# A change to a kernel

A Trainium2 kernel in raw Bass. Each change is traced through the code before it is run; then its result is given, and at the end why.

## The inputs

From the reference program:

~~~python
kernel_name = 'mk_dlrm_tower_d1_rec_r8_2dd2ba'
~~~

The reference program's inputs, by name, type and shape:

~~~text
dense_ctx: float32 [512, 16]
ids: int32 [512, 32]
tbl_0: float32 [1000, 16]
tbl_1: float32 [1250, 16]
tbl_2: float32 [125000, 16]
tbl_3: float32 [1000, 16]
tbl_4: float32 [1000, 16]
tbl_5: float32 [1000, 16]
tbl_6: float32 [1000, 16]
tbl_7: float32 [125000, 16]
tbl_8: float32 [1000, 16]
tbl_9: float32 [12500, 16]
tbl_10: float32 [12500, 16]
tbl_11: float32 [12500, 16]
tbl_12: float32 [1000, 16]
tbl_13: float32 [1000, 16]
tbl_14: float32 [1250, 16]
tbl_15: float32 [125000, 16]
tbl_16: float32 [1250, 16]
tbl_17: float32 [1250, 16]
tbl_18: float32 [1000, 16]
tbl_19: float32 [12500, 16]
tbl_20: float32 [125000, 16]
tbl_21: float32 [12500, 16]
tbl_22: float32 [1250, 16]
tbl_23: float32 [125000, 16]
tbl_24: float32 [125000, 16]
tbl_25: float32 [125000, 16]
tbl_26: float32 [1000, 16]
tbl_27: float32 [1000, 16]
tbl_28: float32 [1250, 16]
tbl_29: float32 [1000, 16]
tbl_30: float32 [1000, 16]
tbl_31: float32 [1250, 16]
W_top1: float32 [208, 512]
b_top1: float32 [512]
W_top2: float32 [512, 256]
b_top2: float32 [256]
W_top3: float32 [256, 1]
L0_rec_W0: float32 [32, 32, 64]
L0_rec_W1: float32 [32, 64, 64]
L0_rec_W2: float32 [32, 64, 64]
~~~

## The kernel

This version passes the check below. Parts that the changes do not touch are left out, as marked.

~~~python
from contextlib import ExitStack
import concourse.bass as bass
from concourse import mybir
B, M, D, K = 512, 32, 16, 64
P = 128
NCH = B // P
GRP = 512
PAIR = 2 * GRP
COLS = P * D
NT0 = M // 2 // 4 + 1
NQ = NT0 - 1
NT = M * K // P
# ... lines 13 to 25 stand in the diff
        self.x0, self.split, self.turn = x0, split, turn
# ... lines 27 to 33 stand in the diff
                if self.by_pool(ph, t):
# ... lines 35 to 41 stand in the diff
        return self.vector[ph, t] + (not self.by_pool(ph, t))
    def pool_after(self, ph, t):
# ... lines 44 to 80 stand in the diff
    ALU, ACT, AX = mybir.AluOpType, mybir.ActivationFunctionType, mybir.AxisListType
    ctx = ExitStack()
    with ctx:
        def sb(name, shape, dt=f32):
            return ctx.enter_context(nc.sbuf_tensor(name, shape, dt))
        def ps(name, shape, dt=f32):
            return ctx.enter_context(nc.psum_tensor(name, shape, dt))
        def sem(name):
            return ctx.enter_context(nc.semaphore(name))
        x0_dram = nc.dram_tensor("x0_dram", (NCH, 2, M, PAIR), f32, kind="Internal").ap()
        x0b = sb("x0b", [P, 2, NT, PAIR])
        w1_sb = sb("w1_sb", [P, NT, K])
        w2_sb = sb("w2_sb", [P, NT, K])
        w0_sb = sb("w0_sb", [P, NT0, K])
# ... lines 95 to 101 stand in the diff
        x0_t = sb("x0_t", [P, 2, COLS // P // 4 * K])
        ident_f = sb("ident_f", [P, P])
        x_pool = sb("x_pool", [P, 2, PAIR])
        z_v = sb("z_v", [P, RING_V, PAIR])
        z_g = sb("z_g", [P, RING_G, PAIR])
        z_a = sb("z_a", [P, RING_A, PAIR])
# ... lines 108 to 113 stand in the diff
        rows_first = z_a[:, 0, 0:M * D].rearrange("p (h j d) -> p h j d", h=2, d=D)
        base_sb = z_g[:, 1, 0:M].bitcast(i32)
        base_first_sb = z_g[:, 1, M:M + M // 2].bitcast(i32)
        early = x0b[:, 1, :, :].rearrange("p t c -> p (t c)")
        w0_all = early[0:M, 0:M * K]
        w0_all_t = early[0:M, M * K:2 * M * K]
# ... lines 120 to 137 stand in the diff
        part0_done, rest1_done, part1_done = sem("part0_done"), sem("rest1_done"), sem("part1_done")
        split_done = sem("split_done")
        turn_done, parts_t_done = sem("turn_done"), sem("parts_t_done")
        x0_turned, x0_copied, ident_done = sem("x0_turned"), sem("x0_copied"), sem("ident_done")
        x0_stored = [sem(f"x0_stored_{p}") for p in range(2)]
        x0b_in = [[sem(f"x0b_in_{p}_{g}") for g in range(NG)] for p in range(2)]
        q_ready = sem("q_ready")
        z_v_made, z_g_made, z_a_made = sem("z_v_made"), sem("z_g_made"), sem("z_a_made")
        z_v_free, z_g_free, z_a_free = sem("z_v_free"), sem("z_g_free"), sem("z_a_free")
        x_ps_done = [sem(f"x_ps_done_{p}") for p in range(2)]
        acts_out = [sem(f"acts_out_{p}") for p in range(2)]
        acts_free = [sem(f"acts_free_{p}") for p in range(2)]
        gathered_first = [sem(f"gathered_first_{i}") for i in range(3)]
        ids_first_ready, ids_all_ready = sem("ids_first_ready"), sem("ids_all_ready")
        top_b_in = sem("top_b_in")
        shifted_a, shifted_v = sem("shifted_a"), sem("shifted_v")
        split_first = [sem(f"split_first_{p}") for p in range(2)]
        turn_first = [sem(f"turn_first_{p}") for p in range(2)]
# ... lines 156 to 168 stand in the diff
            return rows_first[p * K:(p + 1) * K, h, js, :].rearrange("p j d -> p d j")
        def layer0_z(n, first):
            return z_v[:, n % RING_V, :] if first else z_a[:, n % RING_A, :]
        def all_gathered(c):
            return 16 * M * c
# ... lines 174 to 179 left out
        def _(sp):
            def load(c, p, g):
                for first, (lo, hi) in BANDS:
# ... lines 183 to 199 stand in the diff
                    .then_inc(ids_in, 16)
# ... lines 201 to 277 stand in the diff
            act.dma_start(w0_sb[:, 0:NT0 - 1, :], w0_mh.rearrange("(t p) k -> p t k", p=P)).then_inc(w0_in, 16)
            act.dma_start(w0_add, w0_hm.rearrange("(t p) k -> p t k", p=P)).then_inc(w0_in, 16)
# ... lines 280 to 303 left out
            def store_first(p):
                act.wait_ge(x0_turned, p + 1)
                act.activation(x0_t[:, p, :].rearrange("p (h k b) -> p h k b", h=2, b=K),
                               x0_first_ps(p).rearrange("p (k h b) -> p h k b", k=2, b=K), ACT.Copy)\
                    .then_inc(x0_copied, 1)
                act.wait_ge(x0_copied, p + 1)
                for h in range(2):
                    act.dma_start(x0_dram[0, p, h * M // 2:(h + 1) * M // 2, :].rearrange("m (d n) -> (m d) n", n=P),
                                  x0_t[:, p, h * P:(h + 1) * P]).then_inc(x0_stored[p], 16)
            def store_x0(c):
                for p in range(2):
                    act.wait_ge(x0_stored[p], 16 * (c + 1))
                act.wait_ge(x0_turned, c + 2)
                act.activation(x0_t[:, :, :].rearrange("p q (k b) -> p q k b", b=K),
                               q_ps[:, 0:GRP].rearrange("p (k q b) -> p q k b", q=2, b=K), ACT.Copy)\
# ... lines 319 to 357 stand in the diff
                act.wait_ge(gathered_first[step], 16 * (hi - lo))
                act.activation(rows_first[mine, 0, js, :], raw[0:K, p, js, :], ACT.Copy).then_inc(shifted_a, 1)
                act.wait_ge(shifted_a, step + 1)
                act.wait_ge(shifted_v, step + 1)
                for k, made in ((0, part0_done), (1, part1_done)):
                    if k == 1:
                        act.wait_ge(rest1_done, step + 1)
                    for h in range(2):
                        last = act.activation(first_part(k, p, h, js), rest_first(p, h, js), ACT.Copy)
                    last.then_inc(made, 1)
            for i in range(2):
                first_parts(i, 0, *STEPS[i:i + 2])
                if i == 0:
                    store_first(0)
# ... lines 372 to 428 stand in the diff
            dve.tensor_tensor(ids_first[:, :, :], ids_first[:, :, :],
                              base_first_sb.rearrange("p (o j) -> p o j", o=1).to_broadcast([P, 2, M // 2]),
# ... lines 431 to 436 stand in the diff
            dve.memset(features[K:P, 1, :], 0.0).then_inc(zero_done, 1)
            dve.wait_ge(ids_all_in, 32)
            dve.tensor_tensor(ids_all[:, :, :], ids_all[:, :, :],
                              base_sb.rearrange("p (o f) -> p o f", o=1).to_broadcast([P, NCH, M]),
                              ALU.add).then_inc(ids_all_ready, 1)
# ... lines 442 to 469 left out
            def sums(layer, p, c):
                n = 3 * c + layer
# ... lines 472 to 479 stand in the diff
                def shift():
                    dve.wait_ge(gathered_first[step], 16 * (hi - lo))
# ... lines 482 to 488 left out
                def rest2():
# ... lines 490 to 493 left out
                    if hi == M // 2:
                        last.then_inc(split_first[p], 1)
                return [shift, rest1, rest2]
            def half_x(layer, p):
                for half in range(2):
                    made = dve.tensor_scalar(x_ps[half * K:(half + 1) * K, p, GRP:PAIR], acc[K:P, p, :], 0.0,
# ... lines 500 to 506 stand in the diff
                else:
                    hooks.append((SUM_BEFORE, lambda: sums(2, 1, c - 1)))
                if not last:
                    hooks += [(count.split[0], lambda: split1(c + 4)),
                              (count.split[1], lambda: split2(c + 4).then_inc(split_done, 1))]
                for ph in count.phases:
                    layer, p = ph
                    for t in range(NT):
                        steps_at(hooks, ph, t)
                        if count.by_pool(ph, t):
                            continue
                        k = count.vector[ph, t]
                        if t == 0 and first and (layer - 1, p) in SHARED[1:]:
                            dve.wait_ge(z_v_free, RING_V + count.vector_after((layer - 1, p), NT - 1))
                            half_x(layer - 1, p)
# ... lines 522 to 529 stand in the diff
                for step in first_rests(i, 0, *STEPS[i:i + 2]):
# ... lines 531 to 542 stand in the diff
            pe.wait_ge(consts_in, 48)
            pe.wait_ge(zero_done, 2)
            ident = spread_sb[:, NT0, :]
            pe.sem_inc(z_v_free, RING_V)
            pe.sem_inc(z_g_free, RING_G)
            pe.sem_inc(z_a_free, RING_A)
            def turn_parts(c):
                pe.wait_ge(split_done, c)
                pe.wait_ge(x0_copied, c + 2)
                for d in range(D):
                    last = pe.transpose(turned[:, d * P:(d + 1) * P],
                                        parts[:, d, :, :].rearrange("p k m -> p (k m)"), ident)
                last.then_inc(turn_done, 1)
# ... lines 556 to 561 stand in the diff
                    last = pe.transpose(turned[:, col:col + K], parts[mine, d, :, :].rearrange("p k m -> p (k m)"),
                                        ident[mine, mine])
                    if d == D - 1 or p == 0 and d == D // 2 - 1:
                        last.then_inc(turn_first[p], 1)
            def spread_to(dst, j, p):
                for n in range(2):
                    cols = slice(p * PAIR + n * GRP, p * PAIR + (n + 1) * GRP)
                    last = pe.matmul(dst[:, n * GRP:(n + 1) * GRP], spread_sb[:, j, :], parts_t[:, cols],
                                     start=True, stop=True)
                return last
            def turn_x0_first(p):
# ... lines 573 to 578 left out
                last.then_inc(x0_turned, 1)
            def turn_x0(c):
                pe.wait_ge(gathered, all_gathered(c))
                for k in range(4):
# ... lines 583 to 588 stand in the diff
                                     start=start, stop=stop)
                return last
            def layer0_steps(c, p):
                def first():
                    if p == 0:
# ... lines 594 to 600 stand in the diff
                    pe.wait_ge(acts_out[p], 3 * c + 1 if p else 3 * c)
                def tile(t):
                    n = p * NT0 + t
                    pe.wait_ge(z_a_made, c * AN + n + 1)
                    if t + 2 < NT0:
# ... lines 606 to 632 stand in the diff
            for _ in range(WARM):
                pe.matmul(acc[:, 0, 0:P], ident, ident, start=True, stop=True)
            turn_x0_first(0)
# ... lines 636 to 686 stand in the diff
    import concourse.bacc as bacc
    from concourse.bass_utils import run_bass_kernel_spmd
    nc = bacc.Bacc("TRN2", target_bir_lowering=False, num_devices=1)
    arrays = {}
    def give(name, a):
        a = np.ascontiguousarray(a)
        arrays[name] = a
        return nc.dram_tensor(name, a.shape, mybir.dt.from_np(a.dtype), kind="ExternalInput").ap()
# ... lines 695 to 703 left out
    args = [
# ... lines 705 to 722 left out
        nc.dram_tensor("y", (B, 1), mybir.dt.float32, kind="ExternalOutput").ap(),
# ... lines 724 to 727 left out
~~~

## The check

Each version is built for the chip and then run in the instruction-level simulator with its race detector on. The run must end, and the outputs must be finite and agree with the reference within bounds. A version can fail by a data race, a semaphore race, a deadlock, NaN or inf, wrong values, a read of memory that it has not written, or a refusal by the build. The simulator fills memory that was never written with NaN and refuses most reads of bytes that still belong to an earlier tile. The race detector takes semaphore waits and drains, with what follows from them, as order. Queue order serves between TensorE's matmuls and transposes, except in the row-tile case below; on another engine it does not order a compute instruction's write after an earlier compute instruction's read, whatever the distance. It also counts as data races, when nothing orders them, two engines on one PSUM bank and 32-partition quadrant, reads included; two matmuls from different row tiles of one tiling mode into one bank and quadrant; and two Pool instructions in which different Q7 cores both read or both write the same 16 partitions, the cores being counted from each operand's start partition. A wait on an engine's compute instruction covers its earlier compute instructions. Most reads of SBUF or PSUM bytes last written under another tensor's name are refused, padding included.

## Change 1, to the kernel above

~~~diff
--- before.py
+++ after.py
@@ -13,13 +13,13 @@
 TG = 2
 BANDS = ((0, (M, P - M)), (NT, (0, M)), (NT, (P - M, P)))
 NG = NT // TG
-AHEAD = 2
+SPREAD_V = 6
 H1, H2 = 512, 256
 RING_V = 5
 RING_G = 2
 RING_A = 2
 class Plan:
-    def __init__(self, phases, pool_tiles, gathers, l0_pair1, x0, split, turn, l0_pair0, sums):
+    def __init__(self, before, phases, pool_tiles, gathers, l0_pair1, x0, split, turn, l0_pair0, sums):
         self.phases, self.pool_tiles = phases, pool_tiles
         self.gathers = gathers
         self.l0_pair1 = l0_pair1
@@ -27,7 +27,7 @@
         self.l0_pair0 = l0_pair0
         self.sums = sums
         self.vector, self.pool = {}, {}
-        v = g = 0
+        v, g = before.ends if before else (0, 0)
         for ph in phases:
             for t in range(NT):
                 self.vector[ph, t], self.pool[ph, t] = v, g
@@ -35,7 +35,8 @@
                     g += 1
                 else:
                     v += 1
-        self.vector_total, self.pool_total = v, g
+            assert not self.by_pool(ph, NT - 1)
+        self.ends = v, g
     def by_pool(self, ph, t):
         return t in self.pool_tiles[ph]
     def vector_after(self, ph, t):
@@ -44,37 +45,45 @@
         return self.pool[ph, t] + self.by_pool(ph, t)
 SHARED = [(0, 0), (1, 0), (1, 1)]
 WARM = 28
+GATHERS_FIRST = M
 STEPS = (0, 11, M // 2)
-GATHERS_BEFORE = (8, 7)
-BODY = Plan(phases=[(1, 0), (1, 1), (2, 0), (2, 1)],
-            pool_tiles={(1, 0): (10, 13), (1, 1): (4, 7, 10, 11), (2, 0): (0, 2, 6, 9, 11, 13), (2, 1): (7, 13)},
-            gathers={(1, 0): (11, 5), (1, 1): (1, 0, 0, 0), (2, 0): (0, 0, 0, 0, 0, 0)},
-            l0_pair1=[((1, 0), 1), ((1, 0), 2), ((1, 0), 2), ((1, 0), 7), ((1, 0), 8), ((1, 0), 8)],
-            x0=((1, 1), 4), split=[((1, 1), 13), ((1, 1), 15)], turn=((2, 0), 4),
-            l0_pair0=[((2, 1), 2), ((2, 1), 4), ((2, 1), 4), ((2, 1), 6), ((2, 1), 7), ((2, 1), 9)],
-            sums={((1, 0), 6): (0, 0), ((1, 1), 1): (0, 1), ((1, 1), 10): (1, 0), ((2, 0), 8): (1, 1), ((2, 1), 7): (2, 0)})
-FIRST = Plan(phases=[(1, 0), (2, 0), (1, 1), (2, 1)],
-             pool_tiles={(1, 0): (11,), (2, 0): (6, 9, 12, 14), (1, 1): (1, 2, 5, 7, 10, 12, 13), (2, 1): (7, 13)},
-             gathers={(1, 0): (0,), (2, 0): (10, 5, 2, 0), (1, 1): (0, 0, 0, 0, 0, 0, 0)},
-             l0_pair1=[((1, 0), 8), ((1, 0), 9), ((1, 0), 10), ((1, 0), 10), ((2, 0), 0), ((2, 0), 0)],
-             x0=((2, 0), 14), split=[((1, 1), 0), ((1, 1), 1)], turn=((1, 1), 2),
-             l0_pair0=[((1, 1), 12), ((1, 1), 14), ((2, 1), 0), ((2, 1), 0), ((2, 1), 4), ((2, 1), 4)],
-             sums={((1, 0), 8): (0, 0), ((2, 0), 9): (0, 1), ((2, 0), 4): (1, 0), ((2, 1), 11): (1, 1), ((1, 1), 4): (2, 0)})
-PAIR1_SPLIT, PAIR1_X0, PAIR1_TURN = [((1, 0), 2), ((1, 0), 3), ((1, 0), 4)], ((1, 0), 2), ((1, 0), 5)
-LAST = Plan(phases=[(1, 0), (1, 1), (2, 0), (2, 1)],
+FIRST = Plan(None, phases=[(1, 0), (2, 0), (1, 1), (2, 1)],
+             pool_tiles={(1, 0): (), (2, 0): (), (1, 1): (3, 5, 8, 10, 13), (2, 1): (2, 4, 7, 9, 12)},
+             gathers={(1, 1): (0, 0, 0, 0, 0), (2, 1): (0, 0, 0, 0, 0)},
+             l0_pair1=[((2, 0), 5), ((2, 0), 6), ((2, 0), 7), ((2, 0), 9), ((2, 0), 11), ((2, 0), 13)],
+             x0=((1, 1), 1), split=[((1, 1), 3), ((1, 1), 6)], turn=((1, 1), 9),
+             l0_pair0=[((2, 1), 0), ((2, 1), 0), ((2, 1), 0), ((2, 1), 3), ((2, 1), 5), ((2, 1), 7)],
+             sums={((2, 0), 0): (0, 0), ((2, 0), 8): (1, 0), ((1, 1), 2): (0, 1), ((1, 1), 4): (2, 0), ((2, 1), 6): (1, 1)})
+SPREAD_LATER = [(i, ((1, 0), i // 2 - 2)) for i in range(6, 2 * (NT - SPREAD_V))]
+PAIR1_X0, PAIR1_SPLIT, PAIR1_TURN = ((1, 0), 4), [((1, 0), 8), ((1, 0), 15), ((2, 0), 1)], ((2, 0), 3)
+SECOND = Plan(FIRST, phases=[(1, 0), (1, 1), (2, 0), (2, 1)],
+              pool_tiles={(1, 0): (7, 13), (1, 1): (6, 12), (2, 0): (1, 3, 6, 8, 11, 13), (2, 1): (3, 8, 13)},
+              gathers={(1, 0): (14, 5), (1, 1): (8, 5), (2, 0): (0, 0, 0, 0, 0, 0), (2, 1): (6, 6, 6)},
+              l0_pair1=[((1, 0), 1), ((1, 0), 2), ((1, 0), 2), ((1, 0), 7), ((1, 0), 8), ((1, 0), 8)],
+              x0=((2, 0), 0), split=[((2, 0), 3), ((2, 0), 6)], turn=((2, 0), 9),
+              l0_pair0=[((2, 1), 2), ((2, 1), 4), ((2, 1), 4), ((2, 1), 6), ((2, 1), 7), ((2, 1), 9)],
+              sums={((1, 0), 6): (0, 0), ((1, 1), 1): (0, 1), ((1, 1), 10): (1, 0), ((2, 0), 10): (1, 1), ((2, 1), 7): (2, 0)})
+THIRD = Plan(SECOND, phases=[(1, 0), (1, 1), (2, 0), (2, 1)],
+             pool_tiles={(1, 0): (10, 13), (1, 1): (4, 7, 10, 13), (2, 0): (1, 4, 6, 9, 11, 13), (2, 1): (4, 7, 10, 13)},
+             gathers={(1, 0): (9, 5), (1, 1): (0, 0, 0, 0), (2, 0): (0, 0, 0, 0, 0, 0), (2, 1): (0, 0, 0, 0)},
+             l0_pair1=[((1, 0), 1), ((1, 0), 2), ((1, 0), 2), ((1, 0), 7), ((1, 0), 8), ((1, 0), 8)],
+             x0=((1, 1), 15), split=[((2, 0), 3), ((2, 0), 6)], turn=((2, 0), 9),
+             l0_pair0=[((2, 1), 2), ((2, 1), 4), ((2, 1), 4), ((2, 1), 6), ((2, 1), 7), ((2, 1), 9)],
+             sums={((1, 0), 6): (0, 0), ((1, 1), 1): (0, 1), ((1, 1), 10): (1, 0), ((2, 0), 8): (1, 1), ((2, 1), 7): (2, 0)})
+LAST = Plan(THIRD, phases=[(1, 0), (1, 1), (2, 0), (2, 1)],
             pool_tiles={(1, 0): (4, 7, 12), (1, 1): (2, 5, 8, 11), (2, 0): (2, 3, 8, 11, 12), (2, 1): (3, 6, 10, 13, 14)},
-            gathers=None,
+            gathers={},
             l0_pair1=[((1, 0), 1), ((1, 0), 3), ((1, 0), 4), ((1, 0), 5), ((1, 0), 9), ((1, 0), 10)],
             x0=None, split=[], turn=None, l0_pair0=[],
-            sums={((1, 0), 6): (0, 0), ((1, 1), 3): (0, 1), ((1, 1), 8): (1, 0), ((2, 0), 15): (1, 1), ((2, 1), 11): (2, 0)})
+            sums={((1, 0), 6): (0, 0), ((1, 1), 3): (0, 1), ((1, 1), 8): (1, 0), ((2, 0), 15): (1, 1), ((2, 1), 4): (2, 0)})
+PLANS = [FIRST, SECOND, THIRD, LAST]
 SUM_BEFORE = ((1, 0), 4)
-VN, GN = BODY.vector_total, BODY.pool_total
 AN = 2 * NT0
-assert VN % RING_V == 0 and GN % RING_G == 0 and AN % RING_A == 0
-assert (FIRST.vector_total, FIRST.pool_total) == (VN, GN)
-assert FIRST.phases[3] == BODY.phases[3] and FIRST.pool_tiles[2, 1] == BODY.pool_tiles[2, 1]
-assert sum(sum(g) for g in FIRST.gathers.values()) == sum(sum(g) for g in BODY.gathers.values()) \
-    == M - sum(GATHERS_BEFORE)
+PIECES = ((0, B - P), (B - P, B - K), (B - K, B))
+PIECE_HIDDEN1 = [[((2, 0), 3), ((2, 0), 4), ((2, 0), 5), ((2, 0), 6)], [((2, 1), 8)] * 4]
+PIECE_HIDDEN2 = [[((2, 0), 8), ((2, 0), 9), ((2, 0), 10), ((2, 0), 11)], [((2, 1), 10)] * 4]
+PIECE_Y = [((2, 0), 13), ((2, 1), 12)]
+MLP_STEPS = (H1 + H2) // P + 1
 def cin_tower(nc, ids, table, base, base_first, spread, w0, w0_t, w0_diag, w0_mh, w0_hm, w1, w2, w_top1, b_top1,
               w_top2, b_top2, w_top3, dense_t, out):
     f32, bf16, i32 = mybir.dt.float32, mybir.dt.bfloat16, mybir.dt.int32
@@ -95,7 +104,6 @@
         spread_sb = sb("spread_sb", [P, NT0 + 1, P], bf16)
         ids_all = sb("ids_all", [P, NCH, M], i32)
         ids_first = sb("ids_first", [P, 2, M // 2], i32)
-        ids_sb = sb("ids_sb", [P, M], i32)
         rows = sb("rows", [P, M, D])
         parts = sb("parts", [P, D, 4, M], bf16)
         parts_t = sb("parts_t", [P, COLS], bf16)
@@ -108,6 +116,7 @@
         x3 = sb("x3", [P, PAIR])
         features = sb("features", [P, 2, B])
         wt1_b = sb("wt1_b", [P, H1])
+        wt3 = sb("wt3", [P, H2 // P])
         b1_sb = sb("b1_sb", [P, H1 // P])
         b2_sb = sb("b2_sb", [P, H2 // P])
         raw = z_g[:, 0, 0:M * D].rearrange("p (q j d) -> p q j d", q=2, d=D)
@@ -120,18 +129,21 @@
         w0_sum = early[0:M, 2 * M * K:2 * M * K + K]
         w0_twice = early[0:M, 2 * M * K + K:2 * M * K + 2 * K]
         w0_add = early[:, 2 * M * K + 2 * K:2 * M * K + 2 * K + (NT0 - 1) * K].rearrange("p (t k) -> p t k", k=K)
-        late = x0b[:, 0, :, :].rearrange("p t c -> p (t c)")
-        wt1_a = late[:, 0:H1]
-        wt2 = late[:, 3072:4096].rearrange("p (t n) -> p t n", n=H2)
-        wt3 = late[:, 4096:4098]
-        h1 = late[:, 5120:5120 + H1 // P * B].rearrange("p (t c) -> p t c", c=B)
-        h2 = late[:, 7168:7168 + H2 // P * B].rearrange("p (t c) -> p t c", c=B)
-        y_sb = late[:, 8192:8192 + P]
+        select = x0b[:, 1, NT - TG, :].bitcast(bf16).rearrange("p (t j) -> p t j", j=P)
+        wt1_a = rows[:, :, :].rearrange("p m d -> p (m d)")
+        wt2 = parts[:, :, :, :].rearrange("p d k m -> p (d k m)").bitcast(f32).rearrange("p (t n) -> p t n", n=H2)
+        h1_all = z_a[:, :, :].rearrange("p r c -> p (r c)")
+        h2_all = parts_t[:, :].bitcast(f32)
+        y_sb = x0_t[0:1, :, :].rearrange("o p n -> o (p n)")
+        def hidden(i, n, layer):
+            lo, hi = PIECES[i]
+            per = (H1, H2)[layer - 1] // P
+            return (h1_all, h2_all)[layer - 1][:, per * lo + n * (hi - lo):per * lo + (n + 1) * (hi - lo)]
         acc = ps("acc", [P, 2, GRP])
         x_ps = ps("x_ps", [P, 2, PAIR])
         q_ps = ps("q_ps", [P, PAIR])
         turned = q_ps[:, :].bitcast(bf16)
-        ids_in, ids_all_in, ids_ready = sem("ids_in"), sem("ids_all_in"), sem("ids_ready")
+        ids_in, ids_all_in = sem("ids_in"), sem("ids_all_in")
         consts_in, w0_in, w1_in, w2_in, top_in = (sem(n) for n in ("consts_in", "w0_in", "w1_in", "w2_in", "top_in"))
         zero_done, w0_step, w0_ready = sem("zero_done"), sem("w0_step"), sem("w0_ready")
         gathered = sem("gathered")
@@ -156,13 +168,28 @@
         parts_t_a = [sem(f"parts_t_a_{p}") for p in range(2)]
         parts_t_first = sem("parts_t_first")
         x_ps_half = sem("x_ps_half")
-        mlp_mm, mlp_act, y_done, y_out = sem("mlp_mm"), sem("mlp_act"), sem("y_done"), sem("y_out")
-        sp_step, pool_step = sem("sp_step"), sem("pool_step")
+        mlp_mm, mlp_act, y_out = sem("mlp_mm"), sem("mlp_act"), sem("y_out")
+        select_done, x0b_spread_v, x0b_spread_a = sem("select_done"), sem("x0b_spread_v"), sem("x0b_spread_a")
         def q_buffer(pair, j):
             return q_ps[:, :] if j % 2 == 1 else x_ps[:, pair, :]
-        first_q = [x_ps[:, 0, :], q_ps[:, :], x_ps[:, 1, :], x_ps[:, 0, :], q_ps[:, :]]
+        first_q = [x_ps[:, 0, :], q_ps[:, :], x_ps[:, 0, :], q_ps[:, :], x_ps[:, 0, :]]
+        def mlp_ps(i, n, layer):
+            lo, hi = PIECES[i]
+            if i == 0:
+                at = q_ps[:, n % 2 * GRP:n % 2 * GRP + hi - lo]
+            else:
+                col = n * (hi - lo) + (0, GRP, H1 // P * K)[layer - 1]
+                at = (x_ps[:, 0, :] if i == 1 else q_ps[:, :])[:, col:col + hi - lo]
+            return at[0:1, :] if layer == 3 else at
         def x0_first_ps(p):
-            return acc[:, 1, 0:2 * P] if p == 0 else q_ps[:, 0:2 * P]
+            return acc[:, 1, 0:2 * P]
+        def first_tile(i, by_act):
+            t, half = divmod(2 * SPREAD_V * by_act + i, 2)
+            cols = slice(half * GRP, (half + 1) * GRP)
+            made = slice(i % 2 * GRP, (i % 2 + 1) * GRP)
+            return t, half, x0b[:, 0, t, cols], q_ps[:, made] if by_act else x_ps[:, 1, made]
+        def x0b_loaded(c):
+            return 16 * len(BANDS) * (c + 1)
         def first_part(k, p, h, js):
             return parts[p * K:(p + 1) * K, :, k, h * M // 2 + js.start:h * M // 2 + js.stop]
         def rest_first(p, h, js):
@@ -183,17 +210,6 @@
                     src = x0_dram[c, p, first + TG * g:first + TG * (g + 1), :].rearrange("(o m) n -> o (m n)", o=1)
                     sp.dma_start(x0b[lo:hi, p, TG * g:TG * (g + 1), :].rearrange("p t n -> p (t n)"),
                                  src.to_broadcast([hi - lo, TG * PAIR])).then_inc(x0b_in[p][g], 16)
-            def x0_round_trip(c):
-                for p in range(2):
-                    sp.wait_ge(x0_stored[p], 16 * (c + 2))
-                    sp.sem_inc(sp_step, 1)
-                    for g in range(NG):
-                        at = (2, p), TG * g + TG - 1
-                        sp.wait_ge(z_v_made, (c - 1) * VN + max(FIRST.vector_after(*at), BODY.vector_after(*at)))
-                        sp.sem_inc(sp_step, 1)
-                        sp.wait_ge(z_g_made, (c - 1) * GN + max(FIRST.pool_after(*at), BODY.pool_after(*at)))
-                        sp.sem_inc(sp_step, 1)
-                        load(c, p, g)
             for h in range(2):
                 sp.dma_start(ids_first[h * K:(h + 1) * K, :, :],
                              ids[0:P, h * M // 2:(h + 1) * M // 2].rearrange("(q b) j -> b q j", q=2))\
@@ -201,77 +217,69 @@
             sp.dma_start(base_first_sb, base_first).then_inc(ids_in, 16)
             sp.dma_start(ids_all[:, :, :], ids.rearrange("(c p) f -> p c f", p=P)).then_inc(ids_all_in, 16)
             sp.dma_start(base_sb, base).then_inc(ids_all_in, 16)
-            sp.wait_ge(x0_stored[0], 32)
-            for i in range(2 * NG):
-                p, g = divmod(i, NG)
-                if i == NG:
-                    sp.wait_ge(x0_stored[1], 32)
-                    sp.wait_ge(w0_ready, 1)
-                if i >= AHEAD:
-                    sp.wait_ge(x0b_in[(i - AHEAD) // NG][(i - AHEAD) % NG], 16 * len(BANDS))
-                load(0, p, g)
-            with sp.Fori(0, NCH - 1) as c:
-                x0_round_trip(c + 1)
-            sp.wait_ge(z_v_made, (NCH - 1) * VN + LAST.vector_after((2, 0), NT - 1))
-            sp.wait_ge(z_g_made, (NCH - 1) * GN + LAST.pool_after((2, 0), NT - 1))
+            sp.wait_ge(w0_ready, 1)
+            sp.wait_ge(x0_stored[1], 32)
+            for g in range(NG):
+                if g == NG - 1:
+                    sp.wait_ge(x0b_spread_v, 2 * SPREAD_V)
+                    sp.wait_ge(x0b_spread_a, 2 * (NT - SPREAD_V))
+                load(0, 1, g)
+            for c in range(1, NCH):
+                used = PLANS[c - 1]
+                for p in range(2):
+                    sp.wait_ge(x0_stored[p], 16 * (c + 2))
+                    for g in range(NG):
+                        at = (2, p), TG * g + TG - 1
+                        sp.wait_ge(z_v_made, used.vector_after(*at))
+                        if used.pool_after(*at):
+                            sp.wait_ge(z_g_made, used.pool_after(*at))
+                        load(c, p, g)
+            sp.wait_ge(split_done, NCH - 1)
             sp.dma_start(wt1_a, w_top1[0:P, :]).then_inc(top_in, 16)
+            sp.wait_ge(turn_done, NCH - 1)
             sp.dma_start(wt2, w_top2.rearrange("(t p) n -> p t n", p=P)).then_inc(top_in, 16)
-            sp.dma_start(wt3, w_top3).then_inc(top_in, 16)
-            sp.wait_ge(y_done, 1)
-            sp.dma_start(out.rearrange("(c b) o -> c (o b)", b=P), y_sb[0:P:P // NCH, :]).then_inc(y_out, 16)
+            sp.dma_start(wt3[:, :], w_top3).then_inc(top_in, 16)
+            sp.wait_ge(mlp_act, MLP_STEPS * len(PIECES))
+            sp.dma_start(out.rearrange("b o -> o b"), y_sb).then_inc(y_out, 16)
             sp.wait_ge(y_out, 16)
         @block.gpsimd
         def _(pool):
-            def start_gathers(c):
-                if isinstance(c, int):
-                    pool.wait_ge(ids_all_ready, 1)
-                else:
-                    pool.wait_ge(gathered, all_gathered(c - 1))
-                pool.tensor_copy(ids_sb[:, :], ids_all[:, bass.ds(c, 1), :].rearrange("p c f -> p (c f)"))\
-                    .then_inc(ids_ready, 1)
-                pool.wait_ge(ids_ready, c)
-                pool.sem_inc(pool_step, 1)
-                if not isinstance(c, int):
+            def gather(c, f):
+                if f == 0 and c > 1:
                     pool.wait_ge(split_done, c - 1)
-                    pool.sem_inc(pool_step, 1)
-            def gather(f):
                 pool.indirect_dma_start(rows[:, f, :], None, table,
-                                        bass.IndirectOffsetOnAxis(ids_sb[:, f:f + 1], 0)).then_inc(gathered, 16)
-            def phase(ph, c, count, field, gathers=None):
+                                        bass.IndirectOffsetOnAxis(ids_all[:, c, f:f + 1], 0)).then_inc(gathered, 16)
+            def phase(ph, c, gathered_so_far):
                 layer, p = ph
-                for n, t in enumerate(count.pool_tiles[ph]):
-                    for _ in range(gathers[n] if gathers else 0):
-                        gather(field)
-                        field += 1
+                plan = PLANS[c]
+                for n, t in enumerate(plan.pool_tiles[ph]):
+                    for _ in range(plan.gathers[ph][n] if plan.gathers else 0):
+                        if gathered_so_far < (NCH - 1) * M:
+                            gather(1 + gathered_so_far // M, gathered_so_far % M)
+                            gathered_so_far += 1
                     if n == 0:
                         pool.wait_ge(acts_out[p], 3 * c + layer + p)
-                    pool.wait_ge(x0b_in[p][t // TG], 16 * len(BANDS) * (c + 1))
-                    k = count.pool[ph, t]
-                    pool.wait_ge(z_g_free, c * GN + k + 1)
+                    pool.wait_ge(x0b_in[p][t // TG], x0b_loaded(c))
+                    k = plan.pool[ph, t]
+                    pool.wait_ge(z_g_free, k + 1)
                     pool.tensor_tensor(z_g[:, k % RING_G, :], x_pool[:, p, :], x0b[:, p, t, :],
                                        ALU.mult).then_inc(z_g_made, 1)
-                return field
-            def from_layer1(c, count, field):
-                for ph in count.phases[:3]:
-                    field = phase(ph, c, count, field, count.gathers and count.gathers[ph])
+                return gathered_so_far
             pool.wait_ge(ids_first_ready, 1)
             for p in range(2):
                 for j in range(M // 2):
                     pool.indirect_dma_start(raw[:, p, j, :], None, table,
                                             bass.IndirectOffsetOnAxis(ids_first[:, p, j:j + 1], 0))\
                         .then_inc(gathered_first[2 if p else int(j >= STEPS[1])], 16)
-            start_gathers(1)
-            for f in range(sum(GATHERS_BEFORE)):
-                gather(f)
+            pool.wait_ge(ids_all_ready, 1)
+            for f in range(GATHERS_FIRST):
+                gather(1, f)
             pool.wait_ge(split_first[1], 1)
-            from_layer1(0, FIRST, sum(GATHERS_BEFORE))
-            with pool.Fori(1, NCH - 1) as c:
-                start_gathers(c + 1)
-                field = phase((2, 1), c - 1, BODY, 0, GATHERS_BEFORE)
-                from_layer1(c, BODY, field)
-            phase((2, 1), NCH - 2, BODY, 0)
-            from_layer1(NCH - 1, LAST, 0)
-            phase((2, 1), NCH - 1, LAST, 0)
+            so_far = GATHERS_FIRST
+            for c in range(NCH):
+                for ph in PLANS[c].phases:
+                    so_far = phase(ph, c, so_far)
+            assert so_far == (NCH - 1) * M
         @block.scalar
         def _(act):
             act.dma_start(spread_sb[:, :, :], spread.rearrange("t k p -> k t p")).then_inc(consts_in, 16)
@@ -319,39 +327,47 @@
                     .then_inc(x0_copied, 1)
                 act.wait_ge(x0_copied, c + 2)
                 for p in range(2):
-                    act.dma_start(x0_dram[bass.ds(c, 1), p, :, :].rearrange("c m (d n) -> (c m d) n", n=4 * K),
+                    act.dma_start(x0_dram[c, p, :, :].rearrange("m (d n) -> (m d) n", n=4 * K),
                                   x0_t[:, p, :]).then_inc(x0_stored[p], 16)
             def squares(c, p, tiles=range(NT0)):
-                first = isinstance(c, int) and (c, p) == (0, 0)
+                first = (c, p) == (0, 0)
                 for t in tiles:
                     n = p * NT0 + t
                     if not first:
                         act.wait_ge(z_a_free, c * AN + n + 1)
                     act.wait_ge(q_ready, (c * 2 + p) * NT0 + t + 1)
                     act.activation(layer0_z(n, first), first_q[t] if first else q_buffer(p, t), ACT.Square).then_inc(z_a_made, 1)
-            def evict(layer, p, c, count=None):
+            def relu(dst, p, half, groups=(0, 1)):
+                for grp in groups:
+                    last = act.activation(dst[half * K:(half + 1) * K, grp * GRP:(grp + 1) * GRP],
+                                          acc[grp * K:(grp + 1) * K, p, :], ACT.Relu)
+                return last
+            def evict_x(layer, p, c):
                 if layer == 0:
                     act.wait_ge(z_a_free, RING_A + c * AN + (p + 1) * NT0)
                 else:
-                    act.wait_ge(z_v_free, RING_V + c * VN + count.vector_after((layer, p), NT - 1))
-                def relu(dst, half, groups=(0, 1)):
-                    for grp in groups:
-                        last = act.activation(dst[half * K:(half + 1) * K, grp * GRP:(grp + 1) * GRP],
-                                              acc[grp * K:(grp + 1) * K, p, :], ACT.Relu)
-                    return last
-                if isinstance(c, int) and c == 0 and (layer, p) in SHARED:
-                    relu(x_ps[:, p, :], 0, [0])
-                    relu(x_ps[:, p, :], 1, [0]).then_inc(x_ps_done[p], 1)
+                    act.wait_ge(z_v_free, RING_V + PLANS[c].vector_after((layer, p), NT - 1))
+                if layer == 2:
+                    act.wait_ge(acts_free[p], 3 * c + layer + 1)
+                    relu(x3, p, p).then_inc(acts_out[p], 1)
+                else:
+                    shared = c == 0 and (layer, p) in SHARED
+                    relu(x_ps[:, p, :], p, 0, [0] if shared else (0, 1))
+                    relu(x_ps[:, p, :], p, 1, [0] if shared else (0, 1)).then_inc(x_ps_done[p], 1)
+            def copy_x(layer, p, c):
+                if c == 0 and (layer, p) in SHARED:
                     act.wait_ge(x_ps_half, SHARED.index((layer, p)) + 1)
-                elif layer < 2:
-                    relu(x_ps[:, p, :], 0)
-                    relu(x_ps[:, p, :], 1).then_inc(x_ps_done[p], 1)
                 act.wait_ge(acts_free[p], 3 * c + layer + 1)
+                relu(x_pool[:, p, :], p, 0)
+                relu(x_pool[:, p, :], p, 1).then_inc(acts_out[p], 1)
+            def evict(layer, p, c):
+                evict_x(layer, p, c)
                 if layer < 2:
-                    relu(x_pool[:, p, :], 0)
-                    relu(x_pool[:, p, :], 1).then_inc(acts_out[p], 1)
-                else:
-                    relu(x3, p).then_inc(acts_out[p], 1)
+                    copy_x(layer, p, c)
+            def copy_first(i):
+                t, half, dst, src = first_tile(i, True)
+                act.wait_ge(x0b_spread_a, i + 1)
+                act.activation(dst, src, ACT.Copy).then_inc(x0b_in[0][t // TG], 12)
             act.sem_inc(acts_out[1], 1)
             def first_parts(step, p, lo, hi):
                 mine, js = slice(p * K, (p + 1) * K), slice(lo, hi)
@@ -372,57 +388,69 @@
             act.wait_ge(turn_first[0], 1)
             act.activation(parts_t[:, 0:GRP], turned[:, 0:GRP], ACT.Copy).then_inc(parts_t_a[0], 1)
             squares(0, 0)
-            evict(0, 0, 0)
-            store_first(1)
+            for i in range(2):
+                copy_first(i)
+            evict_x(0, 0, 0)
+            act.sem_inc(acts_out[0], 1)
+            for i in range(2, 2 * (NT - SPREAD_V)):
+                if i == 12:
+                    store_first(1)
+                copy_first(i)
             first_parts(2, 1, 0, M // 2)
-            act.wait_ge(turn_first[1], 1)
-            act.activation(parts_t[:, PAIR:COLS], turned[:, 0:PAIR], ACT.Copy).then_inc(parts_t_a[1], 1)
             def next_split(c):
                 act.wait_ge(gathered, all_gathered(c + 1))
                 part0()
                 act.wait_ge(rest1_done, c + 4)
                 part1()
-            def chunk(c, count, last):
+            def mlp_piece(i):
+                done = MLP_STEPS * i
+                act.wait_ge(consts_in, 48)
+                for n in range(H1 // P):
+                    act.wait_ge(mlp_mm, done + (n + 1 if i == 0 else H1 // P))
+                    act.activation(hidden(i, n, 1), mlp_ps(i, n, 1), ACT.Relu, bias=b1_sb[:, n:n + 1])\
+                        .then_inc(mlp_act, 1)
+                for n in range(H2 // P):
+                    act.wait_ge(mlp_mm, done + H1 // P + (n + 1 if i == 0 else H2 // P))
+                    act.activation(hidden(i, n, 2), mlp_ps(i, n, 2), ACT.Relu, bias=b2_sb[:, n:n + 1])\
+                        .then_inc(mlp_act, 1)
+                act.wait_ge(mlp_mm, done + MLP_STEPS)
+                act.activation(y_sb[:, PIECES[i][0]:PIECES[i][1]], mlp_ps(i, 0, 3), ACT.Copy).then_inc(mlp_act, 1)
+            def chunk(c):
+                last = c == NCH - 1
                 squares(c, 1)
                 evict(0, 1, c)
-                evict(1, 0, c, count)
+                evict(1, 0, c)
+                evict(1, 1, c)
                 if not last:
                     store_x0(c + 1)
                     next_split(c)
-                evict(1, 1, c, count)
-                if not last:
                     turn(c + 1)
-                evict(2, 0, c, count)
-                if not last:
+                if last:
+                    mlp_piece(0)
+                evict(2, 0, c)
+                if last:
+                    mlp_piece(1)
+                else:
                     squares(c + 1, 0)
                     evict(0, 0, c + 1)
-                evict(2, 1, c, count)
+                evict(2, 1, c)
+            act.wait_ge(acts_free[0], 2)
+            evict(1, 0, 0)
+            act.wait_ge(turn_first[1], 1)
+            act.activation(parts_t[:, PAIR:COLS], turned[:, 0:PAIR], ACT.Copy).then_inc(parts_t_a[1], 1)
             squares(0, 1)
-            evict(1, 0, 0, FIRST)
             evict(0, 1, 0)
+            evict(2, 0, 0)
             store_x0(1)
             next_split(0)
-            evict(2, 0, 0, FIRST)
             turn(1)
-            squares(1, 0, range(3))
-            evict(1, 1, 0, FIRST)
-            squares(1, 0, range(3, NT0))
+            evict(1, 1, 0)
+            squares(1, 0)
             evict(0, 0, 1)
-            evict(2, 1, 0, FIRST)
-            with act.Fori(1, NCH - 1) as c:
-                chunk(c, BODY, False)
-            chunk(NCH - 1, LAST, True)
-            act.wait_ge(consts_in, 48)
-            for n in range(H1 // P):
-                act.wait_ge(mlp_mm, n + 1)
-                act.activation(h1[:, n, :], x_ps[:, n // 2, (n % 2) * GRP:(n % 2 + 1) * GRP], ACT.Relu,
-                               bias=b1_sb[:, n:n + 1]).then_inc(mlp_act, 1)
-            for n in range(H2 // P):
-                act.wait_ge(mlp_mm, H1 // P + n + 1)
-                act.activation(h2[:, n, :], q_ps[:, n * GRP:(n + 1) * GRP], ACT.Relu,
-                               bias=b2_sb[:, n:n + 1]).then_inc(mlp_act, 1)
-            act.wait_ge(mlp_mm, (H1 + H2) // P + 1)
-            act.activation(y_sb, acc[:, 0, 0:P], ACT.Copy).then_inc(y_done, 1)
+            evict(2, 1, 0)
+            for c in range(1, NCH):
+                chunk(c)
+            mlp_piece(len(PIECES) - 1)
         @block.vector
         def _(dve):
             dve.wait_ge(ids_in, 48)
@@ -431,6 +459,10 @@
                               ALU.add).then_inc(ids_first_ready, 1)
             dve.wait_ge(consts_in, 16)
             dve.tensor_copy(ident_f[:, :], spread_sb[:, NT0, :]).then_inc(ident_done, 1)
+            fields = spread_sb[:, NQ, 0:M].rearrange("p (t o) -> p t o", o=1)
+            dve.tensor_copy(select[:, :, M:P - M], fields[:, 0:NT, :].to_broadcast([P, NT, P - 2 * M]))
+            dve.tensor_copy(select[:, :, 0:M], fields[:, NT:M, :].to_broadcast([P, NT, M]))
+            dve.tensor_copy(select[:, :, P - M:P], fields[:, NT:M, :].to_broadcast([P, NT, M])).then_inc(select_done, 1)
             dve.memset(parts[:, :, 3, :], 0.0).then_inc(zero_done, 1)
             dve.memset(w0_sb[:, NQ, :], 0.0).then_inc(zero_done, 1)
             dve.memset(wt1_b[K:P, :], 0.0).then_inc(zero_done, 1)
@@ -472,8 +504,11 @@
                 dve.wait_ge(acts_out[p], n + 1 + p)
                 half = slice(K, P) if layer == 1 else slice(0, K)
                 src = x3[p * K:(p + 1) * K, :] if layer == 2 else x_pool[half, p, :]
+                if (c, layer, p) == (0, 0, 0):
+                    dve.wait_ge(x_ps_done[p], 1)
+                    src = x_ps[half, p, :]
                 src = src.rearrange("p (d b) -> p b d", b=K)
-                dst = features[half, layer // 2, bass.ds(c * P + p * K, K)]
+                dst = features[half, layer // 2, c * P + p * K:c * P + (p + 1) * K]
                 dve.tensor_reduce(dst, src, AX.X, ALU.add).then_inc(acts_free[p], 1)
             def first_rests(step, p, lo, hi):
                 mine, js = slice(p * K, (p + 1) * K), slice(lo, hi)
@@ -500,7 +535,8 @@
                                              None, ALU.max)
                 made.then_inc(x_ps_half, 1)
                 dve.wait_ge(x_ps_half, SHARED.index((layer, p)) + 1)
-            def chunk(c, count, first, last):
+            def chunk(c):
+                count, first, last = PLANS[c], c == 0, c == NCH - 1
                 hooks = [(at, lambda lp=lp: sums(*lp, c)) for at, lp in count.sums.items()]
                 if first:
                     hooks += zip(PAIR1_SPLIT, first_rests(2, 1, 0, M // 2))
@@ -522,8 +558,8 @@
                         if t == 0:
                             dve.wait_ge(x_ps_done[p], 2 * c + layer)
                         if count.vector[ph, TG * (t // TG)] == k:
-                            dve.wait_ge(x0b_in[p][t // TG], 16 * len(BANDS) * (c + 1))
-                        dve.wait_ge(z_v_free, c * VN + k + 1)
+                            dve.wait_ge(x0b_in[p][t // TG], x0b_loaded(c))
+                        dve.wait_ge(z_v_free, k + 1)
                         dve.tensor_tensor(z_v[:, k % RING_V, :], x_ps[:, p, :], x0b[:, p, t, :],
                                           ALU.mult).then_inc(z_v_made, 1)
             for i in range(2):
@@ -531,12 +567,14 @@
                     step()
             dve.wait_ge(turn_first[0], 2)
             dve.tensor_copy(parts_t[:, GRP:PAIR], turned[:, PAIR:PAIR + GRP]).then_inc(parts_t_first, 1)
+            for i in range(2 * SPREAD_V):
+                t, half, dst, src = first_tile(i, False)
+                dve.wait_ge(x0b_spread_v, i + 1)
+                dve.tensor_copy(dst, src).then_inc(x0b_in[0][t // TG], 12)
             dve.wait_ge(z_a_free, RING_A + NT0)
             half_x(0, 0)
-            chunk(0, FIRST, True, False)
-            with dve.Fori(1, NCH - 1) as c:
-                chunk(c, BODY, False, False)
-            chunk(NCH - 1, LAST, False, True)
+            for c in range(NCH):
+                chunk(c)
             sums(2, 1, NCH - 1)
         @block.tensor
         def _(pe):
@@ -556,6 +594,8 @@
             def turn_first_pair(p):
                 mine = slice(p * K, (p + 1) * K)
                 pe.wait_ge(split_first[p], 1)
+                if p:
+                    pe.wait_ge(x0b_in[0][NG - 1], x0b_loaded(0))
                 pe.wait_ge(x0_copied, p + 1)
                 for d in range(D):
                     col = d * K + (PAIR - GRP) * (p == 0 and d >= D // 2)
@@ -583,6 +623,13 @@
                     last = pe.transpose(q_ps[:, k * P:(k + 1) * P], rows[:, :, :].rearrange("p m d -> p (m d)")[:, k:GRP:4],
                                         ident_f[:, :])
                 last.then_inc(x0_turned, 1)
+            def spread_first(i, by_act):
+                t, half, dst, made = first_tile(i, by_act)
+                if i >= 2:
+                    before, before_half = first_tile(i - 2, by_act)[:2]
+                    pe.wait_ge(x0b_in[0][before // TG], 12 * (2 * (before % TG) + before_half + 1))
+                pe.matmul(made, select[:, t, :], parts_t[:, half * GRP:(half + 1) * GRP], start=True, stop=True)\
+                    .then_inc(x0b_spread_a if by_act else x0b_spread_v, 1)
             def multiply(w, z, p, start, stop):
                 for grp in range(2):
                     last = pe.matmul(acc[grp * K:(grp + 1) * K, p, :], w, z[:, grp * GRP:(grp + 1) * GRP],
@@ -594,7 +641,7 @@
                         pe.wait_ge(parts_t_done, 2 * c)
                     else:
                         pe.wait_ge(z_a_made, c * AN + NT0)
-                        if isinstance(c, int) and c == 0:
+                        if c == 0:
                             pe.wait_ge(parts_t_a[1], 1)
                     for j in range(2):
                         spread_to(q_buffer(p, j), j, p).then_inc(q_ready, 1)
@@ -606,27 +653,66 @@
                         spread_to(q_buffer(p, t + 2), t + 2, p).then_inc(q_ready, 1)
                     multiply(w0_sb[:, t, :], layer0_z(n, False), p, t == 0, t == NT0 - 1).then_inc(z_a_free, 1)
                 return [first] + [lambda t=t: tile(t) for t in range(NT0)]
-            def chunk(c, count, last):
+            def hidden1_step(i, n):
+                lo, hi = PIECES[i]
+                if n == 0:
+                    pe.wait_ge(top_in, 48)
+                    pe.wait_ge(top_b_in, 32)
+                    for p in range(2):
+                        pe.wait_ge(acts_free[p], 3 * (NCH - 1) + 1 if i == 0 else 3 * NCH + (1 if p < i else 0))
+                    if i == 2:
+                        pe.wait_ge(mlp_act, MLP_STEPS)
+                if i == 0 and n >= 2:
+                    pe.wait_ge(mlp_act, n - 1)
+                for half, w in enumerate((wt1_a, wt1_b)):
+                    last = pe.matmul(mlp_ps(i, n, 1), w[:, n * P:(n + 1) * P], features[:, half, lo:hi],
+                                     start=half == 0, stop=half == 1)
+                last.then_inc(mlp_mm, 1)
+            def hidden2_step(i, t):
+                pe.wait_ge(mlp_act, MLP_STEPS * i + (H1 // P if i == 0 else t + 1))
+                for n in range(H2 // P):
+                    last = pe.matmul(mlp_ps(i, n, 2), wt2[:, t, n * P:(n + 1) * P], hidden(i, t, 1), start=t == 0,
+                                     stop=t == H1 // P - 1)
+                    if t == H1 // P - 1:
+                        last.then_inc(mlp_mm, 1)
+            def y_step(i):
+                for t in range(H2 // P):
+                    pe.wait_ge(mlp_act, MLP_STEPS * i + H1 // P + t + 1)
+                    last = pe.matmul(mlp_ps(i, 0, 3), wt3[:, t:t + 1], hidden(i, t, 2), start=t == 0,
+                                     stop=t == H2 // P - 1)
+                last.then_inc(mlp_mm, 1)
+            def chunk(c):
+                count, last = PLANS[c], c == NCH - 1
                 hooks = list(zip(count.l0_pair1, layer0_steps(c, 1)))
-                if count is FIRST:
+                if c == 0:
+                    hooks += [(at, lambda i=i: spread_first(i, True)) for i, at in SPREAD_LATER]
                     hooks += [(PAIR1_X0, lambda: turn_x0_first(1)), (PAIR1_TURN, lambda: turn_first_pair(1))]
                 if not last:
                     hooks += [(count.x0, lambda: turn_x0(c + 1)), (count.turn, lambda: turn_parts(c + 1))]
                     hooks += zip(count.l0_pair0, layer0_steps(c + 1, 0))
+                else:
+                    for i, y_at in enumerate(PIECE_Y):
+                        hooks += [(at, lambda i=i, n=n: hidden1_step(i, n)) for n, at in enumerate(PIECE_HIDDEN1[i])]
+                        hooks += [(at, lambda i=i, t=t: hidden2_step(i, t)) for t, at in enumerate(PIECE_HIDDEN2[i])]
+                        hooks.append((y_at, lambda i=i: y_step(i)))
                 for ph in count.phases:
                     layer, p = ph
                     w = (w1_sb, w2_sb)[layer - 1]
                     for t in range(NT):
                         steps_at(hooks, ph, t)
                         if t == 0:
-                            pe.wait_ge(acts_out[p], 3 * c + layer + p)
+                            if (c, layer, p) == (0, 1, 0):
+                                pe.wait_ge(x_ps_done[p], 1)
+                                pe.wait_ge(x_ps_half, 1)
+                            else:
+                                pe.wait_ge(acts_out[p], 3 * c + layer + p)
                         if count.by_pool(ph, t):
                             k = count.pool[ph, t]
-                            pe.wait_ge(z_g_made, c * GN + k + 1)
+                            pe.wait_ge(z_g_made, k + 1)
                             z, used = z_g[:, k % RING_G, :], z_g_free
                         else:
                             k = count.vector[ph, t]
-                            pe.wait_ge(z_v_made, c * VN + k + 1)
+                            pe.wait_ge(z_v_made, k + 1)
                             z, used = z_v[:, k % RING_V, :], z_v_free
                         multiply(w[:, t, :], z, p, t == 0, t == NT - 1).then_inc(used, 1)
             pe.wait_ge(gathered_first[0], 16 * STEPS[1])
@@ -636,51 +722,33 @@
             turn_first_pair(0)
             pe.wait_ge(parts_t_a[0], 1)
             pe.wait_ge(parts_t_first, 1)
-            for j in range(3):
+            for j in range(2):
                 spread_to(first_q[j], j, 0).then_inc(q_ready, 1)
+            pe.wait_ge(select_done, 1)
             pe.wait_ge(w0_ready, 1)
             for t in range(NT0):
                 pe.wait_ge(z_a_made, t + 1)
-                if t + 3 < NT0:
-                    spread_to(first_q[t + 3], t + 3, 0).then_inc(q_ready, 1)
+                if t + 2 < NT0:
+                    spread_to(first_q[t + 2], t + 2, 0).then_inc(q_ready, 1)
                 multiply(w0_sb[:, t, :], layer0_z(t, True), 0, t == 0, t == NT0 - 1).then_inc(z_a_free, 1)
+                if t == NT0 - 1:
+                    for i in range(2):
+                        spread_first(i, True)
+                for i in range(2 * t, 2 * t + 2):
+                    spread_first(i, False)
+            for i in range(2 * NT0, 2 * SPREAD_V):
+                spread_first(i, False)
+            for i in range(2, 6):
+                spread_first(i, True)
             pe.wait_ge(w1_in, 64)
             pe.wait_ge(w2_in, 64)
-            chunk(0, FIRST, False)
-            with pe.Fori(1, NCH - 1) as c:
-                chunk(c, BODY, False)
-            chunk(NCH - 1, LAST, True)
-            def hidden1(n):
-                return x_ps[:, n // 2, (n % 2) * GRP:(n % 2 + 1) * GRP]
-            pe.wait_ge(top_in, 48)
-            pe.wait_ge(top_b_in, 32)
-            for p in range(2):
-                pe.wait_ge(acts_free[p], 3 * NCH)
+            for c in range(NCH):
+                chunk(c)
             for n in range(H1 // P):
-                pe.matmul(hidden1(n), wt1_a[:, n * P:(n + 1) * P], features[:, 0, :], start=True, stop=False)
-            for cols in (slice(0, B - P), slice(B - P, B)):
-                if cols.stop == B:
-                    for p in range(2):
-                        pe.wait_ge(acts_free[p], 3 * NCH + 1)
-                for n in range(H1 // P):
-                    last = pe.matmul(hidden1(n)[:, cols], wt1_b[:, n * P:(n + 1) * P], features[:, 1, cols],
-                                     start=False, stop=cols.stop == B)
-                    if cols.stop == B:
-                        last.then_inc(mlp_mm, 1)
+                hidden1_step(len(PIECES) - 1, n)
             for t in range(H1 // P):
-                pe.wait_ge(mlp_act, t + 1)
-                for n in range(H2 // P):
-                    last = pe.matmul(q_ps[:, n * GRP:(n + 1) * GRP], wt2[:, t, n * P:(n + 1) * P], h1[:, t, :],
-                                     start=(t == 0), stop=(t == H1 // P - 1))
-                    if t == H1 // P - 1:
-                        last.then_inc(mlp_mm, 1)
-            pe.wait_ge(acts_out[0], 3 * NCH)
-            for t in range(H2 // P):
-                pe.wait_ge(mlp_act, H1 // P + t + 1)
-                for c in range(NCH):
-                    last = pe.matmul(acc[c * P // NCH:c * P // NCH + 1, 0, 0:P], wt3[:, t:t + 1],
-                                     h2[:, t, c * P:(c + 1) * P], start=(t == 0), stop=(t == H2 // P - 1))
-            last.then_inc(mlp_mm, 1)
+                hidden2_step(len(PIECES) - 1, t)
+            y_step(len(PIECES) - 1)
 def kernel(**inputs):
     import ml_dtypes
     import numpy as np
~~~

### Trace

1. Hunks in order.
- Constants and plans: `AHEAD` goes and `SPREAD_V = 6` comes. Four unrolled plans now count cumulatively through `ends`. FIRST has no Pool tiles in (1,0) or (2,0). MLP pieces are added.
- Buffers: `ids_sb` is dropped, `wt3` is its own tensor, and `select` is a view of `x0b[:, 1, 14, :]`. `wt1_a`, `wt2`, `h1_all`, `h2_all` and `y_sb` move to `rows`, `parts`, `z_a`, `parts_t` and `x0_t`.
- PSUM: `first_q` alternates `x_ps[:,0]` and `q_ps`. `x0_first_ps` is always `acc[:,1]`. `first_tile` uses `x_ps[:,1]` and `q_ps`. `mlp_ps` is new.
- SP: pair 0 of chunk 0 is no longer loaded. Pair 1 loads after `w0_ready`, the last group after both spread semaphores.
- Pool: gathers index `ids_all` directly, with static loops.
- ACT: `evict` splits into `evict_x` and `copy_x`, `copy_first` is added, and the order changes.
- DVE: `select` is built, `sums(0,0,0)` reads `x_ps`, and 12 half-tile copies are added.
- PE: `spread_first`, new waits at (0,1,0), and an MLP split over pieces.

2. Does `select` fit, and is it clear of the early weights? One tile row is 1024 fp32 = 2048 bf16 = 16 x 128. Row 14 starts at element 14336, while `w0_add` ends at 4096+128+256 = 4480. Columns 32:96 take fields t and the outer bands take 16+t, as `BANDS` does. All three writes use the tensor `x0b`. PE waits `select_done`, and the overwriting group-7 load waits `x0b_spread_v` 12 and `x0b_spread_a` 20, which are all the spreads.

3. Counts of the half-tile copies. Each adds 12, and a group has 2 tiles x 2 halves = 48 = `x0b_loaded(0)`. DVE owns tiles 0-5 (groups 0-2) and ACT owns 6-15 (groups 3-7), so no group mixes engines. For i=2, PE waits group 0 at 12, for copy 0; for i=3, 24. Copy i is ordered before PE writes that bank at i+2. The halves are 512 fp32 = 2 KiB, so PE writes one bank while the other is read. The Trainium skill, page "DMA: Bandwidth & Descriptors", ties 16 to DMA increments; 12 from a compute instruction is not a DMA count. Nothing printed shows the builder refusing it.

4. `first_q` trip: PE fills j=0 and 1. At t=0 it waits `z_a_made` 1 and refills `x_ps[:,0]` for j=2; at t=1 it refills `q_ps` for j=3; at t=2 it refills `x_ps[:,0]` for j=4. Each square has read its buffer. After t=4, `z_a_made` 5 frees `q_ps` for the ACT spreads.

5. Is there a cycle around `store_first(1)`? ACT runs it after copy 11. PE at (1,0),4 issues spreads 12 and 13, waiting only for copies 10 and 11, then `turn_x0_first(1)`. That gives `x0_turned` 2, and ACT goes on. The reuse of `acc[:,1]` is ordered by `x0_copied` 1, awaited in `turn_first_pair(0)`. Layer 0 of pair 1 writes that bank only after `z_a_made` 6, whose square ACT issues after `store_first(1)`. At (1,0),7 PE issues spreads 18 and 19, so tile 15 of `x0b` arrives without a loop of waits.

6. `turn_first_pair(1)` at (2,0),3 writes `q_ps`. `x0b_in[0][7]` at 48 covers ACT's copies 16 to 19. `split_first[1]` comes from DVE hooks (1,0),8, (1,0),15 and (2,0),1, fed by ACT's `first_parts(2,...)`, which follows the copies and needs nothing later from PE.

7. The (0,0) eviction: `evict_x(0,0,0)` writes columns 0:512 of `x_ps[:,0]`, DVE's `half_x(0,0)` writes 512:1024. `copy_x` is skipped and `act.sem_inc(acts_out[0], 1)` stands in. That `sem_inc` is a sequencer increment and does not signal completion. The sum has its own `dve.wait_ge(x_ps_done[p], 1)`, and DVE waited `x_ps_half` 1, so its reads after these writes are covered. PE's phase start waits both as well.

8. Who overwrites `x_ps[:,0]` next, and after what? In FIRST, `sums` places (0,0) at ((2,0),0). On DVE, at ph=(2,0), t=0, `steps_at` runs first and issues `tensor_reduce` over `x_ps[0:64, 0, 0:1024]`, which increments `acts_free[0]` to 2 (one is the initial credit that `copy_x` assumes). Tile 0 is not a Pool tile. Since (1,0) is in `SHARED[1:]`, DVE next runs `dve.wait_ge(z_v_free, RING_V + count.vector_after((1,0), 15))`, that is 5+16 = 21, then `half_x(1,0)`. Its half=0 instruction writes `x_ps[0:64, 0, 512:1024]`, half of what the reduce reads.

9. Does the wait for 21 cover the reduce? `z_v_free` 21 is PE's multiply of tile 15 in (1,0). That multiply needs `z_v_made` 16, an increment on the DVE product issued before the reduce. PE's hooks in (1,0) wait on `x0b_in`, the gathers and `ident_done`, none of which follow the reduce. So the products' reads of `x_ps` are ordered, and the reduce's read is not.

10. Could another line close it? ACT has `act.wait_ge(acts_free[0], 2)` before `evict(1,0,0)`, which protects ACT's writes to columns 0:512. DVE awaits ACT's `x_ps_done[0]` only after `half_x(1,0)` has issued. `half_x` is fully printed: two `tensor_scalar`, the increment, and a wait on `x_ps_half` after them. `sums` is printed to its `tensor_reduce`, with no wait behind it. The body of `steps_at` is left out; its other uses only dispatch hooks. Queue order on DVE does not order a write after an earlier read under the stated check. The Trainium skill, "VectorE: DVE Perf Modes", likewise says the per-op DRAIN is a start-to-start gap and not a visibility fence. Earlier, the sum read `x_pool`, which DVE never writes, so this pair is new.

11. The rest, briefly. `y_sb` is [1, 512] of `x0_t` (2 x 256). `h1_all` is 2048 columns, 4 x 512. `h2_all` is 1024 fp32, 2 x 512. `wt1_a` waits `split_done` 3 before replacing `rows`, and `wt2` waits `turn_done` 3 before replacing `parts`. The three sizes match and nothing there fails sooner.

12. Weighing: the buffer moves and increments of 12 look closed or legal. The uncovered pair is the `tensor_reduce` of `sums(0,0,0)` and the following `tensor_scalar` of `half_x(1,0)`, both on DVE, over partitions 0-63 and columns 512:1024 of `x_ps[:,0]`. It stands on every schedule, in chunk 0, ahead of any output. The forecast is a reported data race; the numbers themselves would probably be right.

Verdict before the run: it fails with a data race (chance of passing: 13 in 100).

### Result

The version failed with a data race.

~~~text
RaceCondition: Single-core race (core 0)
WRITE(x_ps) without proper synchronization with prior op READ(x_ps) which is DVE instruction #62, but this WRITE is only synchronized with DVE instructions through #61.
Prior Instruction I-1518 : DVE TensorReduce wait:S[x_ps_done_0]>=1 out=[dt.float32@features_set:[[1024, 64], [1, 64]]] in=[dt.float32@x_ps_set:[[2048, 64], [1, 64], [64, 16]]] op=AluOpType.add axis=AxisListType.X  update:S[acts_free_0]++1
Current Instruction I-1520 : DVE TensorScalarPtr wait:S[z_v_free]>=21 out=[dt.float32@x_ps_set+512:[[2048, 64], [1, 512]]] in=[dt.float32@acc_set+65536:[[1024, 64], [1, 512]], 0] op0=AluOpType.max reverse0=False op1=AluOpType.bypass reverse1=False apply_transpose=False is_tensor_scalar_addr=False is_scalar_tensor_tensor=False is_tensor_tensor_scan=False negate_second_output=False 
~~~

## Trying a fix

Steps 8 to 10 found this fault: the READ is I-1518, the reduce of `sums(0, 0, 0)` that increments `acts_free_0`; the WRITE is I-1520, the first instruction of `half_x(1, 0)`, synchronized only through #61. The repair needs DVE to await `acts_free[0]` at 2. Separately, small MLP pieces interleave two hidden2 groups in one bank, whose second start clears the first's written-bits; they get separate banks.

~~~diff
--- before.py
+++ after.py
@@ -179,5 +179,5 @@
                 at = q_ps[:, n % 2 * GRP:n % 2 * GRP + hi - lo]
             else:
-                col = n * (hi - lo) + (0, GRP, H1 // P * K)[layer - 1]
+                col = n * GRP if layer == 2 else n * (hi - lo) + (0, 0, H1 // P * K)[layer - 1]
                 at = (x_ps[:, 0, :] if i == 1 else q_ps[:, :])[:, col:col + hi - lo]
             return at[0:1, :] if layer == 3 else at
@@ -555,4 +555,5 @@
                         if t == 0 and first and (layer - 1, p) in SHARED[1:]:
                             dve.wait_ge(z_v_free, RING_V + count.vector_after((layer - 1, p), NT - 1))
+                            dve.wait_ge(acts_free[p], layer)
                             half_x(layer - 1, p)
                         if t == 0:
@@ -670,5 +671,5 @@
                 last.then_inc(mlp_mm, 1)
             def hidden2_step(i, t):
-                pe.wait_ge(mlp_act, MLP_STEPS * i + (H1 // P if i == 0 else t + 1))
+                pe.wait_ge(mlp_act, MLP_STEPS * i + H1 // P)
                 for n in range(H2 // P):
                     last = pe.matmul(mlp_ps(i, n, 2), wt2[:, t, n * P:(n + 1) * P], hidden(i, t, 1), start=t == 0,
~~~

The reduce brings `acts_free[0]` to 2 and needs nothing later from DVE, so the wait orders the write without a cycle; for pair 1 the earlier sum gives the same count. The hidden2 groups now lie in different banks, and PE writes the first only after all four hidden1 activations have read it. ACT needs no later PE step for those. The main risk is a further race in the many reordered parts, hidden by the early stop. Chance of passing: 77 in 100.

The patched version passed the check.

The pass confirms that the wait closes the race and brings no deadlock; the patched version was not run on a chip. It cures the fault. For pair 1 the new wait is spare order, since that sum reads `x_pool`. `hidden2_step` gives up its overlap with the hidden1 activations in pieces 1 and 2. The bank hunks had no run of their own, so they are not proven. That the reduce makes the count 2 rests on a left-out initial credit.

## Why change 1 failed

The check's own rule decides the race: on DVE, queue order does not order a write after an earlier read. Before the change this sum read `x_pool`, which no printed DVE line writes. Chip harm from this pair is not run: the skill pages measure stale reads after writes on DVE and describe its queue as strict FIFO, but that does not settle this write after a read.

The bank fault rests on the Trainium skill's page "PSUM — Partial Sum Buffer": a matmul that starts a group clears the written-bits of its whole bank in the quadrants it writes, and a later matmul without a start overwrites where the bit is clear. No run showed this fault.

The trace in hindsight. The forecast of a data race was right, and steps 8 to 10 decided it. Step 8's "initial credit" and step 10's view of `steps_at` rest on left-out lines. The message bears out the second; the patched version reached its wait for 2, which agrees with the first.

Step 12 is false in "the numbers themselves would probably be right". In pieces 1 and 2, `mlp_ps` put both layer-2 outputs in one bank: columns 512 and 576, of `x_ps[:, 0]` in piece 1 and of `q_ps` in piece 2. `hidden2_step` gives each its `start` at t = 0, so n = 1 clears n = 0's bits, and at t = 1 the product of n = 0 overwrites its first one. By the PSUM rule, outputs from 384 on would be wrong; no run showed it, because the race stopped the version first. Step 11 checked sizes and two waits, but not the banks of the new groups.

To carry over. When a reduction's source moves to a buffer that its own engine also rewrites, check that the rewrite is ordered after the reduction, by a wait on its increment or on something that follows it, or by a drain, and not only after consumers of earlier work. When accumulation groups are packed for smaller pieces, check that no group's start falls in the PSUM bank and quadrant of another group that still has products to add.
